# A change to a kernel

A Trainium2 kernel in raw Bass. Each change is traced through the code before it is run; then its result is given, and at the end why.

## The inputs

The reference program's inputs, by name, type and shape:

~~~text
x: float32 [8, 512, 256]
cond_8: float32 [8, 8]
L0_cond_skill_gate: float32 [8, 256, 1024]
L0_cond_skill_up: float32 [8, 256, 1024]
L0_cond_skill_down: float32 [8, 1024, 256]
L0_cond_shared_gate: float32 [256, 1024]
L0_cond_shared_up: float32 [256, 1024]
L0_cond_shared_down: float32 [1024, 256]
L1_cond_W_base: float32 [256, 256]
L1_cond_b_base: float32 [256]
L1_cond_As: float32 [8, 16, 256]
L1_cond_Bs: float32 [8, 256, 16]
~~~

## The kernel

This version passes the check below. Parts that the changes do not touch are left out, as marked.

~~~python
from contextlib import ExitStack
import concourse.bass as bass
from concourse import mybir
ALU = mybir.AluOpType
ACT = mybir.ActivationFunctionType
AX_X = mybir.AxisListType.X
F32 = mybir.dt.float32
F32R = mybir.dt.float32r
U32 = mybir.dt.uint32
P = 128
TOP_K = 2
MOE_SCALE = 1.0 / 12
LORA_SCALE = 32.0 / 16
GATE, UP = 0, 1
S2, S3, S4, S1, A11, A22, A12 = range(7)
B11, B21, B22, T1, T2, T3, T4 = range(7)
A21, B12 = S1, T1
BLOCKS_A = [[A11, A12], [A21, A22]]
BLOCKS_B = [[B11, B12], [B21, B22]]
PRODUCTS = [(0, A11, B11, True), (2, S1, T1, True), (3, S3, T3, True), (1, S2, T2, True),
            (0, A12, B21, False), (2, S4, B22, False), (3, A22, T4, False)]
NP = len(PRODUCTS)
BANKS = [0, 2, 3, 1]
def cond_resid_kernel(nc, x, cond, skill_gate, skill_up, skill_down, shared_gate, shared_up,
                      shared_down, w_base, b_base, lora_a, lora_b, out):
    B, S, H = x.shape
    E, _, I = skill_gate.shape
    R = lora_a.shape[1]
    HC = H // P
    IC = I // P
    PAIRS = IC // 2
    PW = 2 * P
    TT = S // P
    K = TOP_K * IC
    Q = B // 2
    NU = Q * PAIRS
# ... lines 37 to 45 stand in the diff
        def psum(name):
            return ctx.enter_context(nc.psum_tensor(name, [P, 512], F32))
        def sem(name):
            return ctx.enter_context(nc.semaphore(name))
        wide = sb("wide", [P, PAIRS, 2 * 2 * NP * P], F32R)
        sh_dn = sb("sh_dn", [P, 2 * PAIRS * 2 * H], F32R)
        xc = [sb(f"xc{n}", [P, 2 * NP * S], F32R) for n in range(2)]
        inner_s = [sb(f"inner_{n}", [P, 4, S], F32R) for n in ("hi", "lo")]
        raw01 = sb("raw01", [P, 2, 6 * PW])
        xbuf = sb("xbuf", [P, 12 * PW])
        post = sb("post", [P, 11 * S])
        stage = sb("stage", [P, 2, HC * S])
# ... lines 58 to 78 left out
        coef_now = sb("coef_now", [P, 3])
        table = sb("table", [P, 1])
        ring = [psum(f"ps_ring{i}") for i in range(4)]
        acc = [[psum(f"ps_acc{b}{m}") for m in range(HC)] for b in range(2)]
        ps_acc = acc[0]
# ... lines 84 to 86 left out
        sh_dram = nc.dram_tensor("sh_scratch", [B, P, HC * S], F32, kind="Internal").ap()
        LO = 2 * NP * P
# ... lines 89 to 94 left out
        def left_c(hl, part, c):
            at = hl * LO + (part * NP + S1 + 2 * c) * P
            return wide[:, 0, at:at + 2 * P]
        def shared_down_of(hl, j, p, m):
            at = ((hl * PAIRS + j) * 2 + p) * H + m * P
            return sh_dn[:, at:at + P]
        def shared_down_pair(hl, j):
            at = (hl * PAIRS + j) * 2 * H
            return sh_dn[:, at:at + 2 * H]
        def right(q, hl, n):
            at = (hl * NP + n) * S
            return xc[q % 2][:, at:at + S]
        def xt(r, c):
            at = (r * HC + c) * S
# ... lines 109 to 114 left out
        s_tmp = stage[:, 1, :].rearrange("p (g n c) -> p g n c", g=2, n=4)
# ... lines 116 to 118 left out
        raw = [raw01[:, 0, :], raw01[:, 1, :], xbuf[:, 0:6 * PW], xbuf[:, 6 * PW:12 * PW]]
        def raw_gu(slot):
            return raw[slot][:, 0:4 * PW]
        def raw_dn(slot):
            return raw[slot][:, 4 * PW:6 * PW]
        def raw4(j):
# ... lines 125 to 140 stand in the diff
        bw_s = [xc[0][:, 4608 + n * H:4608 + (n + 1) * H] for n in range(2)]
        w_eff_s = [xc[0][:, 5120 + n * 512:5120 + (n + 1) * 512] for n in range(2)]
        x1_s = [sh_dn[:, n * 1024:(n + 1) * 1024].rearrange("p (c s) -> p c s", c=HC) for n in range(2)]
        gelu = [g_t[0], g_t[1]]
        inner = [i_t[0], i_t[1]]
        base = post[:, 5 * S:7 * S]
        xf = post[:, 9 * S:11 * S]
        x1 = post[:, 0:2 * S]
        xf_first = xbuf[:, 4 * S:6 * S]
# ... lines 150 to 158 stand in the diff
        sh_landed = [sem(f"sh_landed{j}") for j in range(PAIRS)]
        raw_landed = [sem(f"raw_landed{j}") for j in range(PAIRS)]
        x_landed = [sem(f"x_landed{r}") for r in range(2)]
        xt_stored = [sem(f"xt_stored{r}") for r in range(2)]
        sh_stored = sem("sh_stored")
        x0_landed = sem("x0_landed")
        xf_landed = sem("xf_landed")
        base_landed = sem("base_landed")
# ... lines 167 to 169 left out
        out_landed = sem("out_landed")
        product_done = sem("product_done")
        turned = sem("turned")
        sh_down_done = sem("sh_down_done")
        gate_done = sem("gate_done")
        up_done = sem("up_done")
        down_done = sem("down_done")
        sum_done = sem("sum_done")
        turned_w = sem("turned_w")
# ... lines 179 to 189 left out
        gelu_done = sem("gelu_done")
        inner_hi = sem("inner_hi")
        weights_hi = sem("weights_hi")
# ... lines 193 to 202 left out
        c_done = sem("c_done")
        sh_mul = sem("sh_mul")
# ... lines 205 to 210 left out
        mul_done = sem("mul_done")
        inner_ready = sem("inner_ready")
        weights_ready = sem("weights_ready")
        x_ready = sem("x_ready")
        x1_done = sem("x1_done")
        x1_ready = sem("x1_ready")
        a_ready = sem("a_ready")
# ... lines 218 to 220 left out
        bw_done = sem("bw_done")
        bw_ready = sem("bw_ready")
        w_eff_done = sem("w_eff_done")
# ... lines 224 to 229 stand in the diff
        s_made = sem("s_made")
        t_made = sem("t_made")
        v_done = sem("v_done")
        c22_done = sem("c22_done")
# ... lines 234 to 247 left out
        def products(u, part, n):
            return 8 * PAIRS + NP * matrix_no(u, part) + n + 1
        def rights(q, n):
            return 4 if q == 0 else 4 + NP * (q - 1) + n
# ... lines 252 to 257 stand in the diff
            sg = shared_gate.rearrange("(c p) i -> p c i", p=P)
            su = shared_up.rearrange("(c p) i -> p c i", p=P)
            sd = shared_down.rearrange("(j c p) h -> j p c h", p=P, c=2)
            def load_gate_up(j, gate_landed, up_landed):
                cols = slice(j * PW, (j + 1) * PW)
                sp.dma_start(raw_part(j % 2, GATE), sg[:, :, cols]).then_inc(gate_landed, 16)
                sp.dma_start(raw_part(j % 2, UP), su[:, :, cols]).then_inc(up_landed, 16)
            def load_down(j):
                sp.dma_start(raw_dn(j % 2).rearrange("p (c h) -> p c h", c=2), sd[j]).then_inc(dn_landed[j], 16)
            def load_routed(b, s, pairs):
                e = sp.value_load(top_e[0:1, b, s:s + 1], min_val=0, max_val=E - 1)
                gate = sk_gate[bass.ds(e, 1)].rearrange("e p c i -> (e p) c i")
# ... lines 270 to 277 stand in the diff
            def fill_slot(j, gate, up, down):
                cols = slice(j * PW, (j + 1) * PW)
                sp.dma_start(raw_part(j, GATE), gate[:, :, cols]).then_inc(raw_landed[j], 16)
                sp.dma_start(raw_part(j, UP), up[:, :, cols]).then_inc(raw_landed[j], 16)
                sp.dma_start(raw_dn(j).rearrange("p (c h) -> p c h", c=2), down[j]).then_inc(raw_landed[j], 16)
# ... lines 283 to 295 left out
            def store_shared(q):
                sp.wait_ge(acc0_out, 2 * (q + 1))
                sp.dma_start(sh_dram[2 * q], stage[:, 0, :]).then_inc(sh_stored, 16)
                sp.wait_ge(acc1_out, 2 * (q + 1))
                sp.dma_start(sh_dram[2 * q + 1], stage[:, 1, :]).then_inc(sh_stored, 16)
# ... lines 301 to 367 left out
            def store_blocks(b):
                rows = out[b].rearrange("(a r t) h -> r t a h", r=32, t=TT)
                for m in range(HC):
                    sp.wait_ge(o_ready, b * 2 + m + 1)
                    for g in range(4):
                        h0 = m * P + 32 * g
                        sp.dma_start(rows[:, :, :, h0:h0 + 32],
                                     o_blk[32 * g:32 * (g + 1), m, :].rearrange("r (t a h) -> r t a h", t=TT, h=32))\
                            .then_inc(out_landed, 16)
            def row(b, first, last):
                if first:
                    sp.wait_ge(sh_mul, 4 * NU)
                    sp.wait_ge(sh_stored, 16 * (B - 2))
                    sp.dma_start(base, sh_dram[b]).then_inc(base_landed, 16)
# ... lines 382 to 395 stand in the diff
                                     lora_b[:, c * P:(c + 1) * P, :].rearrange("e p r -> p e r"))\
# ... lines 397 to 405 stand in the diff
                    store_blocks(b - 1)
                if not last:
                    load_routed(b + 1, 0, range(1, PAIRS))
                    load_routed(b + 1, 1, range(0, 2))
            row(0, True, False)
            with sp.Fori(0, (B - 2) // 2) as i:
# ... lines 412 to 419 left out
        def _(pool):
            G = nc.gpsimd
            G.memset(ident[:], 0.0).then_inc(ident_zero, 1)
            pool.wait_ge(ident_zero, 1)
            G.affine_select(out=ident[:], in_=ident[:], compare_op=ALU.not_equal, fill=1.0,
                            base=0, pattern=[[-1, P]], channel_multiplier=1).then_inc(ident_ready, 1)
            def left_sums(j):
                v = raw[j % 2][:, 0:4 * PW].rearrange("p (g c i) -> p g c i", g=2, c=HC)
                a11, a12 = v[:, :, 0, P:PW], v[:, :, 1, P:PW]
                a21, a22 = v[:, :, 0, 0:P], v[:, :, 1, 0:P]
                s1, s2, s3, s4 = (s_tmp[:, :, n, :] for n in (S1, S2, S3, S4))
# ... lines 431 to 449 left out
            for u in range(NU):
# ... lines 451 to 459 left out
                if qn < Q and j == 2:
# ... lines 461 to 463 left out
                    G.tensor_tensor(t_a, xt(0, 1), t_c, ALU.subtract).then_inc(t_made, 1)
                if q > 0:
                    c22(u, UP)
                if qn < Q and j == 1:
                    pool.wait_ge(xt_in, 4 * q + 4)
                    G.tensor_tensor(t_b, xt(1, 1), xt(1, 0), ALU.subtract).then_inc(t_made, 1)
                    pool.wait_ge(t_made, 4 * q + 1)
                    G.tensor_tensor(t_c, xt(1, 1), t_a, ALU.subtract).then_inc(t_made, 1)
                if u < PAIRS - 1:
                    pool.wait_ge(sh_landed[u + 1], 32)
# ... lines 474 to 485 stand in the diff
            def product(dst, left_, right_, start, stop, adds=False):
                for n, (a, b) in enumerate(PASSES):
                    last = pe.matmul(dst, left_[a], right_[b], start=start and n == 0,
                                     stop=stop and n == len(PASSES) - 1, skip_group_check=adds)
                return last
            def output(j, part, t, bank):
                for c in range(HC):
                    last = product(ring[bank][:], [left(j, hl, part, BLOCKS_A[t // 2][c]) for hl in range(2)],
                                   [right(0, hl, BLOCKS_B[c][t % 2]) for hl in range(2)], c == 0, c == HC - 1)
                last.then_inc(product_done, 1)
            def first_unit():
                for c in range(HC):
# ... lines 498 to 507 left out
                    for i, bank in ((0, 0), (1, 2)):
                        last = pe.matmul(ring[bank][:], left(0, 0, GATE, BLOCKS_A[i][c]),
# ... lines 510 to 568 left out
            def shared_down_part(u, p):
# ... lines 570 to 577 left out
                for b in range(2):
                    pe.wait_ge(sh_inner_ready, 4 * u + 2 * p + b + 1)
                    for m in range(HC):
                        last = product(acc[b][m][:], [shared_down_of(hl, j, 1 - p, m) for hl in range(2)],
# ... lines 582 to 584 left out
            def turn(dst, src, c):
                for t in range(TT):
                    last = pe.transpose(dst[:, t * P:(t + 1) * P], src[:, t, c * P:(c + 1) * P], ident[:])
# ... lines 588 to 595 left out
            for u in range(1, NU):
# ... lines 597 to 601 left out
                else:
                    matrix(u, GATE)
                    shared_down_part(u - 1, 0)
                    matrix(u, UP)
                    shared_down_part(u - 1, 1)
            def project(par, k, dst, part):
                j, p = k % IC // 2, k % 2
                for c in range(HC):
                    last = product(dst[:], [ex_gu(hl, j, part, c, p) for hl in range(2)],
# ... lines 611 to 618 stand in the diff
                                   [v[:, k % 4, :] for v in inner_s], k == 0, k == K - 1)
                    if k == K - 1 and m < HC - 1:
                        last.then_inc(sum_done, 1)
                last.then_inc(down_done, 1)
            def fold(b):
                pe.wait_ge(bw_ready, b + 1)
                for c in range(HC):
                    last = product(ps_misc[0][:, c * H:(c + 1) * H],
                                   [v[:, c * P:(c + 1) * P] for v in a_s], [v for v in bw_s], True, True)
                last.then_inc(fold_done, 1)
            def layer1(b):
                pe.wait_ge(x1_ready, b + 1)
                pe.wait_ge(w_eff_ready, b + 1)
                for m in range(HC):
                    for c in range(HC):
                        last = product(ps_misc[m][:], [w[:, c * H + m * P:c * H + (m + 1) * P] for w in w_eff_s],
                                       [v[:, c, :] for v in x1_s], c == 0, c == HC - 1)
                    last.then_inc(l1_done, 1)
# ... lines 637 to 643 stand in the diff
                        pe.wait_ge(inner_hi, b * K + k + 1)
                        one(m, k, 0, 0)
                        one(m, k, 1, 0)
                        pe.wait_ge(inner_ready, b * K + k + 1)
                        last = one(m, k, 0, 1)
                        if m > 0:
                            last.then_inc(down_done, 1)
                    if m == 0:
                        last.then_inc(sum_done, 1)
# ... lines 653 to 675 left out
            def turn_constants():
                pe.wait_ge(layer1_landed, 6 * 16)
                for c in range(HC):
                    for o in range(HC):
                        pe.transpose(ps_misc[0][:, c * H + o * P:c * H + (o + 1) * P],
                                     w_nat[:, o, c * P:(c + 1) * P], ident[:])
                for o in range(HC):
                    last = pe.transpose(ps_misc[1][:, o * P:(o + 1) * P], b_nat[:, o, :], ident[:])
                last.then_inc(turned_w, 1)
            def row(b, par, first):
                pe.wait_ge(x_ready, b + 1)
# ... lines 687 to 701 stand in the diff
                    if k == 1 and first:
                        shared_down_part(NU - 1, 0)
                        shared_down_part(NU - 1, 1)
                    if k < 2 and not first:
                        down(b - 1, K - 2 + k)
                    if k == 2:
                        if first:
                            pe.wait_ge(acc0_out, 2 * Q)
                        else:
                            pe.wait_ge(x1_done, b * 2)
                    if k >= 2:
                        down(b, k - 2)
                    if k == L1_STEP and not first:
                        layer1(b - 1)
                    if k == CONST_STEP and first:
                        pe.wait_ge(acc1_out, 2 * Q)
                        turn_constants()
                    if k == FOLD_STEP:
                        if first:
                            pe.wait_ge(w_turned, 1)
                        else:
                            pe.wait_ge(o_ready, b * 2)
                        fold(b)
# ... lines 725 to 732 left out
        def _(act):
            def take_hi(dst, src):
                return nc.scalar.copy(dst, src)
            def gelu_of(dst, src):
                return nc.scalar.activation(dst, src, ACT.Gelu_apprx_tanh)
# ... lines 738 to 751 left out
            def split_right(qn, n, src):
                if qn > 0 and n == B11:
                    if qn > 1:
                        act.wait_ge(product_done, products(PAIRS * (qn - 1) - 1, UP, NP - 1)
                                    if qn > 2 else 8 * PAIRS)
                if qn > 0 and n in (B11, B21, B22):
                    act.wait_ge(xt_in, 4 * (qn - 1) + (1 if n == B11 else 2 if n == B21 else 4))
                take_hi(right(qn, 0, n), src).then_inc(right_hi, 1)
            def split_routed_gu(b, s, j, freed, count):
                act.wait_ge(raw_landed[j], b * (48 * TOP_K) + 48 * (s + 1))
                act.wait_ge(freed, count)
                take_hi(ex_gu_all(0, j), raw_gu(j))
# ... lines 764 to 771 stand in the diff
                act.wait_ge(sh_mul, nth(u, t))
                if u > 0 and t % 2 == 0:
                    act.wait_ge(sh_down_done, 2 * (u - 1) + t // 2 + 1)
                take_hi(inner_s[0][:, t, :], i_t[t]).then_inc(sh_inner_hi, 1)
            def gelu_block(u, t, bank):
                act.wait_ge(product_done, blocks(u, GATE, t))
                if u > 0:
                    act.wait_ge(sh_mul, nth(u - 1, t))
                gelu_of(g_t[t], ring[bank][:]).then_inc(sh_gelu, 1)
# ... lines 781 to 895 left out
                        .then_inc(o_t_done, 1)
            def layer1_hi(b):
# ... lines 898 to 919 stand in the diff
                        act.wait_ge(sh_down_done, 2 * NU - 1 + k // 2)
                    take_hi(inner_s[0][:, k % 4, :], inner[k % 2]).then_inc(inner_hi, 1)
                    if k == 1 and not first:
                        layer1_hi(b - 1)
                    if k == L1_STEP + 1 and not first:
                        add_bias(b - 1)
                    if first and k == 1:
                        acc0_to_stage(Q - 1)
# ... lines 928 to 936 stand in the diff
                        if first:
                            split_routed(b, 0, j, product_done, products(NU - PAIRS + j, UP, NP - 1))
                        else:
                            split_routed(b, 0, j, down_done, b * K - K + IC + 2 * j + 2)
                    elif k % 2 == 0 and k < 12:
                        split_routed(b, 1, k // 2 - 2, down_done, b * K + k - 2)
                    elif k % 2 == 0 and not last:
                        split_routed(b + 1, 0, k // 2 - 6, down_done, b * K + k - 2)
# ... lines 945 to 953 left out
        def _(dve):
            V = nc.vector
            def take_lo(dst, src, hi):
                return V.tensor_tensor(dst, src, hi.bitcast(F32), ALU.subtract)
# ... lines 958 to 968 left out
            def split_right(qn, n, src, done):
                dve.wait_ge(right_hi, done)
                take_lo(right(qn, 1, n), src, right(qn, 0, n)).then_inc(right_ready, 1)
            def turn_x(qn, r):
                dve.wait_ge(x_landed[r], 16 + 128 * qn)
                if qn > 1:
                    dve.wait_ge(right_hi, rights(qn - 1, NP))
                    dve.wait_ge(right_ready, rights(qn - 1, NP))
                dve.wait_ge(xt_stored[r], 16 * qn)
                blk = x_blk1 if qn == 1 and r == 1 else x_blk
                for c in range(HC):
# ... lines 980 to 987 stand in the diff
                if u > 0:
                    dve.wait_ge(sh_inner_hi, 4 * (u - 1) + t + 1)
                V.tensor_tensor(i_t[t], g_t[t], ring[bank][:], ALU.mult).then_inc(sh_mul, 1)
            def sums(u, part):
                m = matrix_no(u, part)
                dve.wait_ge(product_done, products(u, part, 2))
                dve.wait_ge(copied, 2 * m + 2)
                V.tensor_tensor(v57, ring[3][:], v57, ALU.add).then_inc(v_done, 1)
                dve.wait_ge(product_done, products(u, part, 3))
                V.tensor_tensor(u1, ring[1][:], u1, ALU.add).then_inc(u1_done, 1)
            def off_diagonals(u, part):
                m = matrix_no(u, part)
                dve.wait_ge(u1_done, m + 1)
                for n in range(2):
                    to = (g_t if part == GATE else i_t)[1 + n]
# ... lines 1003 to 1156 left out
            def layer1_sum(b):
                dve.wait_ge(base_ready, b + 1)
                for m in range(HC):
                    if m < HC - 1:
                        dve.wait_ge(sum_done, b + 1)
                    else:
                        dve.wait_ge(down_done, b * K + K)
                    V.tensor_tensor(x1[:, m * S:(m + 1) * S], ps_acc[m][:], base[:, m * S:(m + 1) * S],
                                    ALU.add).then_inc(x1_done, 1)
            def layer1_lo(b):
                for c in range(HC):
                    dve.wait_ge(x1_hi, b * 2 + c + 1)
                    last = take_lo(x1_s[1][:, c, :], x1[:, c * S:(c + 1) * S], x1_s[0][:, c, :])
                last.then_inc(x1_ready, 1)
            def turn_output(b):
                dve.wait_ge(out_landed, b * 128)
# ... lines 1173 to 1183 stand in the diff
                        V.tensor_copy(coef_now[:], coef[:, b, :]).then_inc(coef_ready, 1)
                        dve.wait_ge(coef_ready, b + 1)
                    if first and k < 2:
                        dve.wait_ge(sh_inner_hi, 4 * (NU - 1) + k + 1)
                    V.scalar_tensor_tensor(out=inner[k % 2], in0=gelu[k % 2], scalar=coef_now[:, s:s + 1],
                                           in1=ring[2 + k % 2][:], op0=ALU.mult, op1=ALU.mult)\
                        .then_inc(mul_done, 1)
                    if k == 1 and not first:
                        layer1_sum(b - 1)
                    dve.wait_ge(inner_hi, b * K + k + 1)
# ... lines 1194 to 1201 left out
                    elif k % 2 == 0 and k < 12:
                        split_routed(b, 1, k // 2 - 2)
                    elif k % 2 == 0 and not last:
                        split_routed(b + 1, 0, k // 2 - 6)
                    if k == L1_STEP + 1 and not first:
# ... lines 1207 to 1227 stand in the diff
                c, cols = LAST_PARTS[n]
                dve.wait_ge(x1_hi, (B - 1) * 2 + n + 1)
                take_lo(x1_s[1][:, c, cols], x1[:, c * S:(c + 1) * S][:, cols], x1_s[0][:, c, cols])\
                    .then_inc(x1_ready, 1)
            row(0, 0, True, False)
# ... lines 1233 to 1274 left out
~~~

## The check

Each version is built for the chip and then run in the instruction-level simulator with its race detector on. The run must end, and the outputs must be finite and agree with the reference within bounds. A version can fail by a data race, a semaphore race, a deadlock, NaN or inf, wrong values, a read of memory that it has not written, or a refusal by the build. The simulator fills memory that was never written with NaN and refuses most reads of bytes that still belong to an earlier tile.

## Change 1, to the kernel above

~~~diff
--- before.py
+++ after.py
@@ -37,9 +37,15 @@
     assert HC == 2 and TT == 4 and E * R == P and H == 256 and S == 512 and E == 8
     assert PAIRS == 4 and Q == 4
     L1_STEP = 3
-    CONST_STEP = 7
-    FOLD_STEP = 12
+    CONST_STEP = 4
+    BW_STEP = 5
+    BW_SPLIT_STEP = 8
+    FOLD_STEP = 9
+    W_EFF_STEP = 12
     X_STEP = 10
+    SEVEN = [3, 5, 7]
+    NS = len(SEVEN)
+    HS = S // 2
     with ExitStack() as ctx:
         def sb(name, shape, dt=F32):
             return ctx.enter_context(nc.sbuf_tensor(name, shape, dt))
@@ -125,16 +131,34 @@
             return raw[j % 2][:, 0:4 * PW].rearrange("p (g n c) -> p g n c", g=2, n=4)
         def raw_part(slot, part):
             return raw[slot][:, part * 2 * PW:(part + 1) * 2 * PW].rearrange("p (c i) -> p c i", c=HC)
+        EX = 6 * PW
+        def ex_all(hl, j):
+            return wide[:, j, hl * EX:(hl + 1) * EX]
         def ex_gu_all(hl, j):
-            return wide[:, j, hl * 1024:(hl + 1) * 1024]
+            return wide[:, j, hl * EX:hl * EX + 4 * PW]
         def ex_dn_all(hl, j):
-            return wide[:, j, 2048 + hl * 512:2048 + (hl + 1) * 512]
+            return wide[:, j, hl * EX + 4 * PW:(hl + 1) * EX]
         def ex_gu(hl, j, part, c, p):
-            at = hl * 1024 + (part * HC + c) * PW + p * P
+            at = hl * EX + (part * HC + c) * PW + p * P
             return wide[:, j, at:at + P]
         def ex_dn(hl, j, p, m):
-            at = 2048 + hl * 512 + p * H + m * P
+            at = hl * EX + 4 * PW + p * H + m * P
             return wide[:, j, at:at + P]
+        def sums_x(hl):
+            return xc[1][:, hl * 1024:(hl + 1) * 1024]
+        def sums_w(n_s, hl):
+            at = 2048 + n_s % 2 * 2048 + hl * 1024
+            return xc[1][:, at:at + 1024].rearrange("p (g n c) -> p g n c", g=2, n=4)
+        def ex_left(n_s, hl, part, n):
+            if n in (S1, S2, S3, S4):
+                return sums_w(n_s, hl)[:, part, n, :]
+            c, p = {A11: (0, 1), A12: (1, 1), A22: (1, 0)}[n]
+            return ex_gu(hl, SEVEN[n_s] % PAIRS, part, c, p)
+        def ex_right(par, hl, n):
+            if n in (T1, T2, T3, T4):
+                return sums_x(hl)[:, (n - T1) * HS:(n - T1 + 1) * HS]
+            at = {B11: 0, B21: S, B22: S + HS}[n]
+            return x_cur(par, hl)[:, at:at + HS]
         def x_cur(par, hl):
             return xc[0][:, par * 2048 + hl * 1024:par * 2048 + (hl + 1) * 1024]
         a_s = [xc[0][:, 4096 + n * H:4096 + (n + 1) * H] for n in range(2)]
@@ -150,9 +174,13 @@
         o_row = stage[:, 0, :].rearrange("p (t h) -> p t h", t=TT)
         o_t = post[:, 0:2 * S].rearrange("p (m s) -> p m s", m=HC)
         o_blk = stage[:, 0, :].rearrange("p (m s) -> p m s", m=HC)
-        a_nat = stage[:, 1, 0:H]
-        b_nat = stage[:, 1, H:2 * H].rearrange("p (c n) -> p c n", c=HC)
-        w_nat = stage[:, 1, 2 * H:4 * H].rearrange("p (c h) -> p c h", c=HC)
+        a_nat = post[:, 0:H]
+        b_nat = post[:, H:2 * H].rearrange("p (c n) -> p c n", c=HC)
+        w_nat = post[:, 2 * H:4 * H].rearrange("p (c h) -> p c h", c=HC)
+        t_tmp = stage[:, 0, :]
+        ex_u1, ex_v, ex_c12 = (post[:, n * S:(n + 1) * S] for n in range(3))
+        ex_c2 = post[:, 0:2 * S].rearrange("p (t n) -> p t n", t=2)
+        inner_pair = post[:, 7 * S:9 * S]
         gate0_landed = sem("gate0_landed")
         up0_landed = sem("up0_landed")
         dn_landed = [sem(f"dn_landed{j}") for j in range(PAIRS)]
@@ -224,6 +252,22 @@
         w_eff_ready = sem("w_eff_ready")
         o_ready = sem("o_ready")
         o_t_done = sem("o_t_done")
+        ex_product = sem("ex_product")
+        ex_copied = sem("ex_copied")
+        ex_v_done = sem("ex_v_done")
+        ex_u1_done = sem("ex_u1_done")
+        ex_c_done = sem("ex_c_done")
+        ex_c22_done = sem("ex_c22_done")
+        ex_gelu = sem("ex_gelu")
+        ex_mul = sem("ex_mul")
+        ex_s1_made = sem("ex_s1_made")
+        ex_s_made = sem("ex_s_made")
+        ex_s_hi = sem("ex_s_hi")
+        ex_s_ready = sem("ex_s_ready")
+        ex_t1_made = sem("ex_t1_made")
+        ex_t_made = sem("ex_t_made")
+        ex_t_hi = sem("ex_t_hi")
+        ex_t_ready = sem("ex_t_ready")
         ident_zero = sem("ident_zero")
         ident_ready = sem("ident_ready")
         s1_made = sem("s1_made")
@@ -252,6 +296,11 @@
         LEFT_BLOCKS = [3, 4, 6, 8]
         LEFT_SUMS = [5, 7, 9, 10]
         LAST_PARTS = [(c, slice(h * S // 2, (h + 1) * S // 2)) for c in range(2) for h in range(2)]
+        PER_ROW = K - 2 * NS
+        def whole(b, k):
+            return b * PER_ROW + k - 2 * sum(2 * pr < k for pr in SEVEN)
+        def seventh(b, k):
+            return b * NS + sum(2 * pr < k for pr in SEVEN)
         block = ctx.enter_context(nc.Block())
         @block.sync
         def _(sp):
@@ -270,8 +319,12 @@
                 up = sk_up[bass.ds(e, 1)].rearrange("e p c i -> (e p) c i")
                 down = sk_down[bass.ds(e, 1)].rearrange("e j p c h -> (e j) p c h")
                 for j in pairs:
-                    if s > 0:
+                    if s > 0 and j in SEVEN:
+                        sp.wait_ge(ex_s_made, seventh(b, 2 * j + 2))
+                    elif s > 0:
                         sp.wait_ge(weights_ready, b * (TOP_K * PAIRS) + j + 1)
+                    elif PAIRS + j in SEVEN:
+                        sp.wait_ge(ex_s_made, seventh(b, 2 * (PAIRS + j) + 2) - NS)
                     else:
                         sp.wait_ge(weights_ready, b * (TOP_K * PAIRS) - PAIRS + j + 1)
                     fill_slot(j, gate, up, down)
@@ -382,14 +435,8 @@
                     sp.wait_ge(sh_inner_hi, 4 * NU)
                     sp.wait_ge(sh_inner_ready, 4 * NU)
                     sp.dma_start(xf, xt_dram[b]).then_inc(xf_landed, 16)
-                    store_shared(Q - 1)
-                else:
-                    sp.wait_ge(x1_done, b * 2)
-                    sp.wait_ge(sh_stored, 16 * B)
-                    sp.dma_start(base, sh_dram[b]).then_inc(base_landed, 16)
-                load_routed(b, 1, range(2, PAIRS))
-                if first:
-                    sp.wait_ge(sh_stored, 16 * B)
+                    sp.wait_ge(c_done, 4 * (NU - PAIRS))
+                    sp.wait_ge(c22_done, 2 * (NU - PAIRS))
                     sp.dma_start(a_nat, lora_a.rearrange("e r c -> (e r) c")).then_inc(layer1_landed, 16)
                     for c in range(HC):
                         sp.dma_start(b_nat[:, c, :].rearrange("p (e r) -> p e r", e=E),
@@ -397,9 +444,16 @@
                             .then_inc(layer1_landed, 16)
                     sp.dma_start(w_nat, w_base.rearrange("(c p) h -> p c h", p=P))\
                         .then_inc(layer1_landed, 16)
+                    store_shared(Q - 1)
+                else:
+                    sp.wait_ge(x1_done, b * 2)
+                    sp.wait_ge(sh_stored, 16 * B)
+                    sp.dma_start(base, sh_dram[b]).then_inc(base_landed, 16)
+                load_routed(b, 1, range(2, PAIRS))
                 if not last:
                     sp.wait_ge(base_ready, b + 1)
                     sp.wait_ge(x_ready, b + 1)
+                    sp.wait_ge(ex_t_made, b + 1)
                     sp.dma_start(xf, xt_dram[b + 1]).then_inc(xf_landed, 16)
                     load_routed(b + 1, 0, range(0, 1))
                 if not first:
@@ -474,12 +528,54 @@
                     pool.wait_ge(left_hi, LEFT_SUMS[u])
                     pool.wait_ge(left_ready, LEFT_SUMS[u])
                     left_sums(u + 1)
-            def row(b):
+            def sums_of_x(b, first):
+                pool.wait_ge(xf_landed, b * 16 + 16)
+                if first:
+                    pool.wait_ge(sh_stored, 16 * B)
+                else:
+                    pool.wait_ge(out_landed, b * 128 - 128)
+                    pool.wait_ge(ex_t_ready, b)
+                t1, t2, t3, t4 = (t_tmp[:, n * HS:(n + 1) * HS] for n in range(4))
+                b11, b12, b21, b22 = (xf[:, n * HS:(n + 1) * HS] for n in range(4))
+                G.tensor_tensor(t1, b12, b11, ALU.subtract).then_inc(ex_t1_made, 1)
+                G.tensor_tensor(t3, b22, b12, ALU.subtract)
+                pool.wait_ge(ex_t1_made, 2 * b + 1)
+                G.tensor_tensor(t2, b22, t1, ALU.subtract).then_inc(ex_t1_made, 1)
+                pool.wait_ge(ex_t1_made, 2 * b + 2)
+                G.tensor_tensor(t4, b21, t2, ALU.subtract).then_inc(ex_t_made, 1)
+            def sums_of_weights(b, n_s):
+                s_, j = divmod(SEVEN[n_s], PAIRS)
+                st = b * NS + n_s
+                pool.wait_ge(raw_landed[j], b * (48 * TOP_K) + 48 * (s_ + 1))
+                pool.wait_ge(ex_s_ready, st)
+                v = raw_gu(j).rearrange("p (g c i) -> p g c i", g=2, c=HC)
+                a11, a12 = v[:, :, 0, P:PW], v[:, :, 1, P:PW]
+                a21, a22 = v[:, :, 0, 0:P], v[:, :, 1, 0:P]
+                s1, s2, s3, s4 = (s_tmp[:, :, n, :] for n in (S1, S2, S3, S4))
+                G.tensor_tensor(s1, a21, a22, ALU.add).then_inc(ex_s1_made, 1)
+                G.tensor_tensor(s3, a11, a21, ALU.subtract)
+                pool.wait_ge(ex_s1_made, 2 * st + 1)
+                G.tensor_tensor(s2, s1, a11, ALU.subtract).then_inc(ex_s1_made, 1)
+                pool.wait_ge(ex_s1_made, 2 * st + 2)
+                pool.wait_ge(weights_ready, b * (TOP_K * PAIRS) + SEVEN[n_s] + 1)
+                G.tensor_tensor(s4, a12, s2, ALU.subtract).then_inc(ex_s_made, 1)
+            def ex_c22(b, n_s):
+                st = b * NS + n_s
+                pool.wait_ge(ex_v_done, st + 1)
+                pool.wait_ge(ex_u1_done, st + 1)
+                G.tensor_tensor(ex_v, ex_v, ex_u1, ALU.add).then_inc(ex_c22_done, 1)
+            def row(b, first):
+                sums_of_x(b, first)
+                sums_of_weights(b, 0)
                 pool.wait_ge(base_landed, b * 16 + 16)
-                pool.wait_ge(xf_landed, b * 16 + 16)
                 G.tensor_tensor(base, base, xf, ALU.add).then_inc(base_ready, 1)
-            with pool.Fori(0, B) as i:
-                row(i)
+                for n_s in range(NS):
+                    ex_c22(b, n_s)
+                    if n_s < NS - 1:
+                        sums_of_weights(b, n_s + 1)
+            row(0, True)
+            with pool.Fori(1, B) as i:
+                row(i, False)
         @block.tensor
         def _(pe):
             PASSES = [(0, 0), (0, 1), (1, 0)]
@@ -611,8 +707,33 @@
                                    [x_cur(par, hl)[:, c * S:(c + 1) * S] for hl in range(2)],
                                    c == 0, c == HC - 1)
                 return last
+            def seven_products(b, par, k, n_s):
+                st = b * NS + n_s
+                for n, (bank, a_, b_, opens) in enumerate(PRODUCTS):
+                    if n == 0:
+                        pe.wait_ge(gelu_done, whole(b, k - 1))
+                    elif n == 1:
+                        pe.wait_ge(ex_s_ready, st + 1)
+                        pe.wait_ge(ex_t_ready, b + 1)
+                        pe.wait_ge(mul_done, whole(b, k - 1))
+                    elif n == 2:
+                        pe.wait_ge(mul_done, whole(b, k))
+                    elif n == 3:
+                        pe.wait_ge(gelu_done, whole(b, k))
+                    elif n in (4, 5):
+                        pe.wait_ge(ex_copied, 2 * st + n - 3)
+                    else:
+                        pe.wait_ge(ex_v_done, st + 1)
+                    for part in (GATE, UP):
+                        last = product(ring[bank][:, part * HS:(part + 1) * HS],
+                                       [ex_left(n_s, hl, part, a_) for hl in range(2)],
+                                       [ex_right(par, hl, b_) for hl in range(2)],
+                                       opens and part == GATE, True, True)
+                    last.then_inc(ex_product, 1)
+            def down_chunk(k):
+                return 1 - k % 2 if k // 2 in SEVEN else k % 2
             def down(b, k):
-                j, p = k % IC // 2, k % 2
+                j, p = k % IC // 2, down_chunk(k)
                 pe.wait_ge(inner_ready, b * K + k + 1)
                 for m in range(HC):
                     last = product(ps_acc[m][:], [ex_dn(hl, j, p, m) for hl in range(2)],
@@ -637,7 +758,7 @@
             def down_last():
                 b = B - 1
                 def one(m, k, hl_w, hl_x):
-                    return pe.matmul(ps_acc[m][:], ex_dn(hl_w, k % IC // 2, k % 2, m), inner_s[hl_x][:, k % 4, :],
+                    return pe.matmul(ps_acc[m][:], ex_dn(hl_w, k % IC // 2, down_chunk(k), m), inner_s[hl_x][:, k % 4, :],
                                      start=False, stop=k == K - 1 and (hl_w, hl_x) == (0, 1))
                 for m in range(HC):
                     for k in (K - 2, K - 1):
@@ -687,15 +808,30 @@
                 for k in range(K):
                     if k % 2 == 0:
                         pe.wait_ge(weights_ready, b * (TOP_K * PAIRS) + k // 2 + 1)
-                    if k >= 2 or not first:
-                        pe.wait_ge(gelu_done, b * K + k - 1)
+                    if k // 2 in SEVEN:
+                        if k % 2 == 0:
+                            seven_products(b, par, k, SEVEN.index(k // 2))
+                            down(b, k - 2)
+                            down(b, k - 1)
+                        continue
+                    behind_seven = k // 2 - 1 in SEVEN or (k < 2 and not first)
+                    st = seventh(b, k)
+                    if behind_seven:
+                        if k % 2 == 0:
+                            pe.wait_ge(ex_mul, 3 * st - 2)
+                        else:
+                            pe.wait_ge(ex_u1_done, st)
+                    elif k >= 2:
+                        pe.wait_ge(gelu_done, whole(b, k - 1))
                     elif k == 0:
                         pe.wait_ge(sh_mul, 4 * (NU - 1) + 1)
                     else:
                         pe.wait_ge(u1_done, 2 * (NU - PAIRS))
                     project(par, k, ring[k % 2], GATE).then_inc(gate_done, 1)
-                    if k >= 2 or not first:
-                        pe.wait_ge(mul_done, b * K + k - 1)
+                    if behind_seven:
+                        pe.wait_ge(ex_c_done, 2 * st - 1 + k % 2)
+                    elif k >= 2:
+                        pe.wait_ge(mul_done, whole(b, k - 1))
                     else:
                         pe.wait_ge(c_done, 4 * (NU - PAIRS) - 1 + k)
                     project(par, k, ring[2 + k % 2], UP).then_inc(up_done, 1)
@@ -764,8 +900,9 @@
             def split_routed_dn(j):
                 take_hi(ex_dn_all(0, j), raw_dn(j)).then_inc(weights_hi, 1)
             def split_routed(b, s, j, freed, count):
-                split_routed_gu(b, s, j, freed, count)
-                split_routed_dn(j)
+                act.wait_ge(raw_landed[j], b * (48 * TOP_K) + 48 * (s + 1))
+                act.wait_ge(freed, count)
+                take_hi(ex_all(0, j), raw[j]).then_inc(weights_hi, 1)
             act.wait_ge(ident_ready, 1)
             gelu_of(table[:], ident[:, 0:1])
             def inner_part(u, t):
@@ -898,22 +1035,76 @@
                 for c in range(HC):
                     act.wait_ge(x1_done, b * 2 + c + 1)
                     take_hi(x1_s[0][:, c, :], x1[:, c * S:(c + 1) * S]).then_inc(x1_hi, 1)
+            def split_sums_x(b, first):
+                act.wait_ge(ex_t_made, b + 1)
+                if first:
+                    act.wait_ge(product_done, products(NU - 1, UP, NP - 1))
+                else:
+                    act.wait_ge(ex_product, b * (NP * NS))
+                take_hi(sums_x(0), t_tmp).then_inc(ex_t_hi, 1)
+            def split_sums_w(b, n_s):
+                st = b * NS + n_s
+                act.wait_ge(ex_s_made, st + 1)
+                act.wait_ge(ex_product, st * NP)
+                take_hi(sums_w(n_s, 0), s_tmp).then_inc(ex_s_hi, 1)
+            def ex_copy_out(b, n_s, first):
+                st = b * NS + n_s
+                if n_s == 0:
+                    if first:
+                        act.wait_ge(turned_w, 1)
+                        act.wait_ge(a_ready, 1)
+                    else:
+                        act.wait_ge(o_ready, b * 2)
+                for n, to, bank in ((0, ex_u1, 0), (1, ex_v, 2)):
+                    act.wait_ge(ex_product, st * NP + n + 1)
+                    if n == 0:
+                        act.wait_ge(ex_mul, 3 * st)
+                    nc.scalar.copy(to, ring[bank][:]).then_inc(ex_copied, 1)
+            def ex_gelu_of(b, k, n_s):
+                st = b * NS + n_s
+                act.wait_ge(ex_product, st * NP + 5)
+                act.wait_ge(mul_done, whole(b, k))
+                gelu_of(gelu[0][:, 0:HS], ring[0][:, 0:HS]).then_inc(ex_gelu, 1)
+                act.wait_ge(ex_c_done, 2 * st + 1)
+                gelu_of(gelu[0][:, HS:S], ex_c12[:, 0:HS]).then_inc(ex_gelu, 1)
+                act.wait_ge(ex_c_done, 2 * st + 2)
+                act.wait_ge(ex_c22_done, st + 1)
+                gelu_of(gelu[1].rearrange("p (t n) -> p t n", t=2), ex_c2[:, :, 0:HS]).then_inc(ex_gelu, 1)
+            def ex_inner_hi(b, k, n_s):
+                st = b * NS + n_s
+                act.wait_ge(ex_mul, 3 * st + 3)
+                act.wait_ge(down_done, b * K + k - 2)
+                take_hi(inner_s[0][:, k % 4:k % 4 + 2, :],
+                        inner_pair.rearrange("p (t n) -> p t n", t=2)).then_inc(inner_hi, 2)
             def row(b, par, first, last):
                 for k in range(K):
-                    act.wait_ge(gate_done, b * K + k + 1)
-                    if k >= 2 or not first:
-                        act.wait_ge(mul_done, b * K + k - 1)
+                    if k // 2 in SEVEN:
+                        if k % 2 == 0:
+                            n_s = SEVEN.index(k // 2)
+                            ex_copy_out(b, n_s, first)
+                            if k < 12:
+                                split_routed(b, 1, k // 2 - 2, down_done, b * K + k - 2)
+                            elif not last:
+                                split_routed(b + 1, 0, k // 2 - 6, down_done, b * K + k - 2)
+                            ex_gelu_of(b, k, n_s)
+                            ex_inner_hi(b, k, n_s)
+                        continue
+                    act.wait_ge(gate_done, whole(b, k) + 1)
+                    if k < 2 and first:
+                        act.wait_ge(sh_mul, 4 * (NU - 1) + k + 1)
+                    elif k // 2 - 1 in SEVEN or k < 2:
+                        act.wait_ge(ex_mul, 3 * seventh(b, k))
                     else:
-                        act.wait_ge(sh_mul, 4 * (NU - 1) + k + 1)
+                        act.wait_ge(mul_done, whole(b, k - 1))
                     nc.scalar.activation(gelu[k % 2], ring[k % 2][:], ACT.Gelu_apprx_tanh)\
                         .then_inc(gelu_done, 1)
-                    if k == FOLD_STEP - 3:
+                    if k == BW_SPLIT_STEP:
                         act.wait_ge(bw_done, b + 1)
                         take_hi(bw_s[0], bw[:]).then_inc(bw_hi, 1)
-                    if k == FOLD_STEP + 2:
+                    if k == W_EFF_STEP + 1:
                         act.wait_ge(w_eff_done, b + 1)
                         take_hi(w_eff_s[0], w_eff[:]).then_inc(w_eff_hi, 1)
-                    act.wait_ge(mul_done, b * K + k + 1)
+                    act.wait_ge(mul_done, whole(b, k) + 1)
                     if k >= 4 or not first:
                         act.wait_ge(down_done, b * K + k - 3)
                     else:
@@ -928,9 +1119,13 @@
                     if first and k == CONST_STEP:
                         act.wait_ge(layer1_landed, 6 * 16)
                         take_hi(a_s[0], a_nat).then_inc(a_hi, 1)
+                    if k == (5 if first else 3):
+                        split_sums_x(b, first)
+                    if k % 2 == 1 and k // 2 + 1 in SEVEN:
+                        split_sums_w(b, SEVEN.index(k // 2 + 1))
                     if k == X_STEP - 1 and not last:
                         act.wait_ge(xf_landed, b * 16 + 32)
-                        act.wait_ge(up_done, b * K)
+                        act.wait_ge(ex_product, b * (NP * NS))
                         take_hi(x_cur(1 - par, 0), xf).then_inc(x_hi, 1)
                     if k in (0, 2):
                         j = 2 + k // 2
@@ -980,8 +1175,7 @@
                     V.transpose(xt(r, c), blk[:, c, :]).then_inc(xt_in, 1)
             def split_routed(b, s, j):
                 dve.wait_ge(weights_hi, b * (TOP_K * PAIRS) + PAIRS * s + j + 1)
-                take_lo(ex_gu_all(1, j), raw_gu(j), ex_gu_all(0, j))
-                take_lo(ex_dn_all(1, j), raw_dn(j), ex_dn_all(0, j)).then_inc(weights_ready, 1)
+                take_lo(ex_all(1, j), raw[j], ex_all(0, j)).then_inc(weights_ready, 1)
             def mul_block(u, t, bank):
                 dve.wait_ge(sh_gelu, nth(u, t))
                 dve.wait_ge(product_done, blocks(u, UP, t))
@@ -1173,11 +1367,57 @@
                 for m in range(HC):
                     dve.wait_ge(o_t_done, b * 2 + m + 1)
                     V.transpose(o_blk[:, m, :], o_t[:, m, :]).then_inc(o_ready, 1)
+            def split_sums_x(b):
+                dve.wait_ge(ex_t_hi, b + 1)
+                take_lo(sums_x(1), t_tmp, sums_x(0)).then_inc(ex_t_ready, 1)
+            def split_sums_w(b, n_s):
+                dve.wait_ge(ex_s_hi, b * NS + n_s + 1)
+                take_lo(sums_w(n_s, 1), s_tmp, sums_w(n_s, 0)).then_inc(ex_s_ready, 1)
+            def ex_inner(b, s, to, g, up):
+                V.scalar_tensor_tensor(out=to, in0=g, scalar=coef_now[:, s:s + 1], in1=up,
+                                       op0=ALU.mult, op1=ALU.mult).then_inc(ex_mul, 1)
+            def ex_seven(b, k, n_s):
+                st = b * NS + n_s
+                s = k // IC
+                dve.wait_ge(ex_product, st * NP + 3)
+                dve.wait_ge(ex_copied, 2 * st + 2)
+                V.tensor_tensor(ex_v, ring[3][:], ex_v, ALU.add).then_inc(ex_v_done, 1)
+                dve.wait_ge(ex_product, st * NP + 4)
+                V.tensor_tensor(ex_u1, ring[1][:], ex_u1, ALU.add).then_inc(ex_u1_done, 1)
+                dve.wait_ge(ex_gelu, 3 * st + 1)
+                dve.wait_ge(inner_ready, b * K + k)
+                ex_inner(b, s, inner[0][:, 0:HS], gelu[0][:, 0:HS], ring[0][:, HS:S])
+                dve.wait_ge(ex_product, st * NP + 6)
+                dve.wait_ge(ex_u1_done, st + 1)
+                V.tensor_tensor(ex_c12, ring[2][:], ex_u1, ALU.add).then_inc(ex_c_done, 1)
+                dve.wait_ge(ex_product, st * NP + 7)
+                dve.wait_ge(ex_c22_done, st + 1)
+                V.tensor_tensor(ex_u1, ring[3][:], ex_u1, ALU.add).then_inc(ex_c_done, 1)
+                dve.wait_ge(ex_gelu, 3 * st + 2)
+                dve.wait_ge(ex_c_done, 2 * st + 1)
+                ex_inner(b, s, inner[0][:, HS:S], gelu[0][:, HS:S], ex_c12[:, HS:S])
+                dve.wait_ge(ex_gelu, 3 * st + 3)
+                dve.wait_ge(ex_c_done, 2 * st + 2)
+                ex_inner(b, s, inner[1].rearrange("p (t n) -> p t n", t=2),
+                         gelu[1].rearrange("p (t n) -> p t n", t=2), ex_c2[:, :, HS:S])
+                dve.wait_ge(inner_hi, b * K + k + 2)
+                take_lo(inner_s[1][:, k % 4:k % 4 + 2, :], inner_pair.rearrange("p (t n) -> p t n", t=2),
+                        inner_s[0][:, k % 4:k % 4 + 2, :]).then_inc(inner_ready, 2)
             def row(b, par, first, last):
                 for k in range(K):
                     s = k // IC
-                    dve.wait_ge(gelu_done, b * K + k + 1)
-                    dve.wait_ge(up_done, b * K + k + 1)
+                    if k // 2 in SEVEN:
+                        if k % 2 == 0:
+                            if k < 12:
+                                split_routed(b, 1, k // 2 - 2)
+                            elif not last:
+                                split_routed(b + 1, 0, k // 2 - 6)
+                            ex_seven(b, k, SEVEN.index(k // 2))
+                        continue
+                    dve.wait_ge(gelu_done, whole(b, k) + 1)
+                    dve.wait_ge(up_done, whole(b, k) + 1)
+                    if k % 2 == 0 and (k // 2 - 1 in SEVEN or (k == 0 and not first)):
+                        dve.wait_ge(inner_ready, b * K + k)
                     if k == 0:
                         if first:
                             dve.wait_ge(coef_done, 2)
@@ -1207,21 +1447,25 @@
                         turn_output(b - 1)
                     if k == CONST_STEP and first:
                         layer1_constants()
-                    if k == FOLD_STEP - 4:
+                    if k == BW_STEP:
                         dve.wait_ge(b_t_done, 1)
                         V.tensor_scalar(bw[:], b_t[:], coef_now[:, TOP_K:TOP_K + 1], None, ALU.mult)\
                             .then_inc(bw_done, 1)
-                    if k == FOLD_STEP - 3:
+                    if k == BW_SPLIT_STEP:
                         dve.wait_ge(bw_hi, b + 1)
                         take_lo(bw_s[1], bw[:], bw_s[0]).then_inc(bw_ready, 1)
+                    if k == (5 if first else 3):
+                        split_sums_x(b)
+                    if k % 2 == 1 and k // 2 + 1 in SEVEN:
+                        split_sums_w(b, SEVEN.index(k // 2 + 1))
                     if k == X_STEP - 1 and not last:
                         dve.wait_ge(x_hi, b + 2)
                         take_lo(x_cur(1 - par, 1), xf, x_cur(1 - par, 0)).then_inc(x_ready, 1)
-                    if k == FOLD_STEP + 1:
+                    if k == W_EFF_STEP:
                         dve.wait_ge(fold_done, b + 1)
                         dve.wait_ge(w_id_done, HC)
                         V.tensor_tensor(w_eff[:], ps_misc[0][:], w_id[:], ALU.add).then_inc(w_eff_done, 1)
-                    if k == FOLD_STEP + 2:
+                    if k == W_EFF_STEP + 1:
                         dve.wait_ge(w_eff_hi, b + 1)
                         take_lo(w_eff_s[1], w_eff[:], w_eff_s[0]).then_inc(w_eff_ready, 1)
             def last_lo(n):
~~~

### Trace

1. The diff in order:
   - Steps: CONST 4, BW 5, BW_SPLIT 8, FOLD 9, W_EFF 12; SEVEN=[3,5,7], NS=3, HS=256.
   - Views: `wide` is relaid with EX=1536; `sums_x` and `sums_w` lie in `xc[1]`, with `ex_left` and `ex_right`.
   - `a_nat`, `b_nat`, `w_nat` move from stage 1 to `post[0:1024]`; `t_tmp` is stage 0; `ex_u1`, `ex_v`, `ex_c12` are post 0, 512, 1024; `inner_pair` is post 7S:9S.
   - Sixteen semaphores; counters `whole` (10 per row) and `seventh` (3 per row).
   - SP: reload waits, constant loads earlier, an extra wait before `xf`.
   - Pool: sums of x, sums of weights, `ex_c22`.
   - PE: `seven_products` on ring banks 0 to 3, `down_chunk`, new waits.
   - ACT and DVE: one split per slot, splits of sums, the seven-product epilogue, shifted steps.

2. Layout. `wide[:, j]` has 2\*2\*7\*128=3584 elements; two EX blocks end at 3072. `sums_w` ends at 2048+2048+1024+1024=6144 of 7168, and `sums_x` ends at 2048. No SBUF tensor grows. Hi-down moves to 1024:1536, which ACT writes only behind its wait on `freed` for that slot, so that area is free by then. Closed.

3. Algebra. Pool makes T1=B12-B11, T3=B22-B12, T2=B22-T1, T4=B21-T2, and S1=A21+A22, S2=S1-A11, S3=A11-A21, S4=A12-S2. Bank 0 ends as A11B11+A12B21. `ex_u1` = A11B11+S2T2; `ex_v` = S1T1+S3T3; C12 = bank 2 (S1T1+S4B22)+u1; C21 = bank 3 (S3T3+A22T4)+u1; C22 = v+u1. All four are right. A11 maps to `(0, 1)`, so the first inner half belongs to chunk 1, and `down_chunk` gives `1 - k % 2`. `down_last` uses it too.

4. Does UP in columns 256:512 destroy GATE's sum? Start is `opens and part == GATE`, first pass only. The Trainium skill's PSUM page says the first such matmul clears the bits of the whole bank; UP then finds clear bits and overwrites, and later products add. Closed.

5. Bank reuse at k=6, b=0. n=0 waits `gelu_done` whole(0,5)=5, so the gelu of k=4 has left bank 0. n=1 waits `mul_done` 5 (bank 2), n=2 waits 6 (bank 3), n=3 waits `gelu_done` 6 (bank 1). n=4 and n=5 wait `ex_copied` 1 and 2, and n=6 waits `ex_v_done` 1. At k=10, whole(0,9)=7 counts 0..5 and 8: right. At k=14, whole(0,13)=9 likewise.
   Behind it, k=8: st=1, bank 0 waits `ex_mul` 1, bank 2 `ex_c_done` 1; k=9: bank 1 `ex_u1_done` 1, bank 3 `ex_c_done` 2. A new row has st=3b, covering n_s=2. ACT reads bank 0 for gelu and DVE reads it only after `ex_gelu` 3st+1, so the two do not collide.

6. Epilogue buffers. Can C21 overwrite `ex_u1` while Pool still reads it? DVE waits `ex_c22_done`. ACT's last gelu waits `ex_c_done` 2st+2 and `ex_c22_done`. The next `ex_u1` copy waits `ex_mul` 3\*st. Same-engine reads on DVE carry waits: `ex_u1_done`, `ex_c_done`. `inner_s` slots are 2:4 for k=6, 10, 14; `down_done` b\*K+k-2 frees k-4 and k-3. `inner_hi` and `inner_ready` rise by 2, and PE's wait for k=6 is 7, met by 8 after both halves are written. Closed for data.

7. Is an increment of 2 on an ACT or DVE instruction legal? The skill's overview says "compute semaphores by 1", where DMA uses 16. Nothing printed shows the builder enforcing this. It stays open as a build risk.

8. `post[0:1024]` in row 0. SP waits `sh_mul` 4\*NU=64, `c_done` 48 and `c22_done` 24 before the constants land. `ex_copy_out` waits `turned_w` and `a_ready`, after the reads of `w_nat`, `b_nat` and `a_nat`. In row b>0, `x1` is written at k=1 by DVE, after its own `ex_seven` of the previous row; `o_t` is finished by `o_ready` b\*2, which `ex_copy_out` waits for. The body of `layer1_constants` is left out; no verdict rests on it.

9. Stage. Pool's first sums wait `sh_stored` 16\*B, so both halves have been stored. For b=2, `t_tmp` waits `out_landed` 128, which is row 0's output, stored in row 1. DVE's `turn_output(b-1)` writes `o_blk` at k=4, after `split_sums_x` took the lo part at k=3: in between DVE waits `inner_hi`, which ACT raises only after its wait for DVE's own k=4 `mul_done`. ACT's hi read came before through `ex_t_hi`. `s_tmp` is rewritten only after `ex_s_ready` st. t3 and s3 carry no increment, but the last sum on the same strict-FIFO queue does, and each Q7 core works its own partitions.

10. `xc[1]`. The first `sums_x` waits for the last shared product; later ones wait `ex_product` 21b. `sums_w` waits st\*7. The `x_cur(1-par)` write at k=9 waits `ex_product` 21b, which is the last seven-product of the row before. SP reloads `xf` after `base_ready`, `x_ready` and `ex_t_made`: every reader is covered.

11. Raw slots. Pair 3 reads slot 3; load (b,1,3) waits seventh(b,8)=3b+1. Pair 5: load (b+1,0,1) waits 3(b+1)+2-3=3b+2. Pair 7: load (b+1,0,3) waits 3b+3. Pool's s4 waits `weights_ready` for the same pair (8b+4, 8b+6, 8b+8), so `ex_s_made` also implies that the splits have read the slot.

12. Is there a cycle? Row 0: Pool needs `sh_stored` and weights pair 3 (DVE k=2). ACT k=5 splits the sums, DVE k=5 follows, and PE n=1 at k=6 proceeds. ACT at k=6 copies out first, then splits slot 1 on `down_done` 4, from down(3) issued at k=5. PE's down(4) and down(5) follow the products. At k=10 the split needs `down_done` 8, met at k=9; at k=14 it needs 12, met at k=13. Pool n_s=1 needs weights pair 5 (DVE k=6) and n_s=2 pair 7 (k=10), both before k=9 and k=13 consume the sums. Base add follows pair 3's sums, and SP's earlier waits (8b+3, 3b+1) do not depend on it. No cycle.

13. Moved steps. All of 4, 5, 8, 9, 12 and 13 are whole steps (pairs 2, 4, 6), so no `continue` drops them. `bw_done` at 5, split at 8, fold at 9 and `w_eff` at 12 keep their order. PE at k=4 waits `acc1_out` 8, whose increment lies in left-out lines; SP loads the constants before `store_shared`, so `layer1_landed` does not depend on it.

14. Weighing: no data hazard, cycle or wrong sum was found. The open point is the increment by 2, with the left-out constants code behind it. The riskiest new access is DVE's overwrite of `ex_u1` while Pool forms C22, closed by `dve.wait_ge(ex_c22_done, st + 1)`. The forecast is that the version passes.

Verdict before the run: it passes the check (chance of passing: 77 in 100).

### Result

The version passed the check.

## Why change 1 passed

A near version deadlocked:

~~~text
DeadlockException: Deadlock detected!
simulate(): machine quiescent with 29 timeline(s) still parked — deadlock:
  core 0 I-1206: parked on SemWait { wait: SyncWait { sync_type: semaphore, id: 184, ant_name: Some("ex_v_done"), wait_mode: sem_ge_reg, wait_value: None, wait_reg: Some("Pool_tmp_1203") }, receive_overhead_ns: 8 }
  core 0 I-3240: parked on SemWait { wait: SyncWait { sync_type: semaphore, id: 179, ant_name: Some("w_eff_ready"), wait_mode: sem_ge_reg, wait_value: None, wait_reg: Some("PE_tmp_3113") }, receive_overhead_ns: 29 }
[cut]
~~~

From that version to this one:

~~~diff
--- before.py
+++ after.py
@@ -39,5 +39,8 @@
     L1_STEP = 3
     CONST_STEP = 4
-    FOLD_STEP = 12
+    BW_STEP = 5
+    BW_SPLIT_STEP = 8
+    FOLD_STEP = 9
+    W_EFF_STEP = 12
     X_STEP = 10
     SEVEN = [3, 5, 7]
@@ -1096,8 +1099,8 @@
                     nc.scalar.activation(gelu[k % 2], ring[k % 2][:], ACT.Gelu_apprx_tanh)\
                         .then_inc(gelu_done, 1)
-                    if k == FOLD_STEP - 3:
+                    if k == BW_SPLIT_STEP:
                         act.wait_ge(bw_done, b + 1)
                         take_hi(bw_s[0], bw[:]).then_inc(bw_hi, 1)
-                    if k == FOLD_STEP + 2:
+                    if k == W_EFF_STEP + 1:
                         act.wait_ge(w_eff_done, b + 1)
                         take_hi(w_eff_s[0], w_eff[:]).then_inc(w_eff_hi, 1)
@@ -1445,9 +1448,9 @@
                     if k == CONST_STEP and first:
                         layer1_constants()
-                    if k == FOLD_STEP - 4:
+                    if k == BW_STEP:
                         dve.wait_ge(b_t_done, 1)
                         V.tensor_scalar(bw[:], b_t[:], coef_now[:, TOP_K:TOP_K + 1], None, ALU.mult)\
                             .then_inc(bw_done, 1)
-                    if k == FOLD_STEP - 3:
+                    if k == BW_SPLIT_STEP:
                         dve.wait_ge(bw_hi, b + 1)
                         take_lo(bw_s[1], bw[:], bw_s[0]).then_inc(bw_ready, 1)
@@ -1459,9 +1462,9 @@
                         dve.wait_ge(x_hi, b + 2)
                         take_lo(x_cur(1 - par, 1), xf, x_cur(1 - par, 0)).then_inc(x_ready, 1)
-                    if k == FOLD_STEP + 1:
+                    if k == W_EFF_STEP:
                         dve.wait_ge(fold_done, b + 1)
                         dve.wait_ge(w_id_done, HC)
                         V.tensor_tensor(w_eff[:], ps_misc[0][:], w_id[:], ALU.add).then_inc(w_eff_done, 1)
-                    if k == FOLD_STEP + 2:
+                    if k == W_EFF_STEP + 1:
                         dve.wait_ge(w_eff_hi, b + 1)
                         take_lo(w_eff_s[1], w_eff[:], w_eff_s[0]).then_inc(w_eff_ready, 1)
~~~

`continue` skips both steps of every pair in `SEVEN = [3, 5, 7]`, that is k = 6, 7, 10, 11, 14 and 15, on ACT and DVE alike. Side work keyed to one of those steps and written behind the `continue` is never emitted. The place most easily broken is therefore the choice of step numbers.

In the near version `FOLD_STEP = 12`. The sum into `w_eff` ran at `FOLD_STEP + 1` = 13. Both the ACT hi copy and the DVE lo split stood at `FOLD_STEP + 2` = 14, inside pair 7. No instruction then increments `w_eff_hi` or `w_eff_ready`.

PE's `layer1(b - 1)` first runs in row 1 at k = 3 and waits `pe.wait_ge(w_eff_ready, b + 1)`, with 1 as its target. I-3240 is parked on exactly that semaphore. Pool's I-1206 on `ex_v_done` is a consequence: likely row 1's `ex_c22`, since PE never reaches row 1's k = 6 products.

The passing version sets `W_EFF_STEP = 12` and makes the split at `W_EFF_STEP + 1` = 13, in whole pair 6. The other moved work stands at 4, 5, 8 and 9, also outside the seven pairs. The order holds: `bw` made at 5, split at 8, folded at 9, `w_eff` at 12. The deciding rule comes from the code, and the message confirms the missing increment.

The trace in hindsight. The forecast was right. Step 13 decided it: steps 4, 5, 8, 9, 12 and 13 lie in pairs 2, 4 and 6, "so no `continue` drops them". That is the near version's fault, excluded in advance, though the step does not follow it to `layer1`. The recounts agree: `whole(0,9)` is 7, `whole(0,13)` is 9, and the reload waits are 3b+1, 3b+2 and 3b+3. The result settles step 7 for build and simulator: `inner_hi` and `inner_ready` may rise by 2. The Trainium skill's overview says compute semaphores increment by 1; chip behaviour was not run. Steps 8 and 13 rested partly on left-out lines, the body of `layer1_constants` and the increments of `acc1_out`.

To carry over. When a loop gains a `continue` for some steps, list every side job keyed to a step number or an offset from one, on each engine, and check that none falls on a skipped step while another engine still waits for its semaphore.
